# Attention operand stacks: interleaved partition layout with fewer placement DMAs, zero-filled maximum rows, and half-by-half hand-over of the row and stack banks

A Trainium2 kernel in raw Bass, reviewed for correctness before it was run.

## The reference

~~~python
import numpy as np
import jax
import jax.numpy as jnp
def _softmax(x, axis=-1):
    return jax.nn.softmax(x, axis=axis)
def _gelu(x):
    return jax.nn.gelu(x, approximate=True)
def _silu(x):
    return jax.nn.silu(x)
def _sigmoid(x):
    return jax.nn.sigmoid(x)
def _layernorm(x, axis=-1, eps=1e-05):
    m = jnp.mean(x, axis=axis, keepdims=True)
    v = jnp.var(x, axis=axis, keepdims=True)
    return (x - m) / jnp.sqrt(v + eps)
def _scatter_add(tgt, idx, src, axis=0):
    return tgt.at[idx].add(src)
def _segment_sum(src, seg, n):
    return jax.ops.segment_sum(src, seg, n)
kernel_name = 'mk_macaron_d1_jaxref_r8_f5131b'
def setup_inputs(seed: int=0):
    np.random.seed(seed)
    _w = jnp.asarray
    def _L0_attn_setup():
        import jax, jax.numpy as jnp
        import numpy as np
        E2M1_GRID = jnp.array([0.0, 0.5, 1.0, 1.5, 2.0, 3.0, 4.0, 6.0], dtype=jnp.float32)
        E2M1_MIDS = (E2M1_GRID[1:] + E2M1_GRID[:-1]) / 2.0
        FP4_MAX = 6.0
        FP8_E4M3_MAX = 448.0
        def nvfp4_quant_dequant(w):
            O, I = w.shape
            w16 = w.reshape(O, I // 128, 8, 16)
            amax128 = jnp.max(jnp.abs(w16), axis=(-2, -1))
            outer = amax128 / (FP4_MAX * FP8_E4M3_MAX)
            outer = jnp.where(outer > 0, outer, 1.0)
            amax16 = jnp.max(jnp.abs(w16), axis=-1)
            inner = amax16 / FP4_MAX / outer[..., None]
            inner = inner.astype(jnp.float8_e4m3fn).astype(jnp.float32)
            scale = outer[..., None] * inner
            safe = jnp.where(scale > 0, scale, 1.0)[..., None]
            code = w16 / safe
            a = jnp.abs(code)
            idx = jnp.searchsorted(E2M1_MIDS, a)
            q = E2M1_GRID[idx] * jnp.sign(code)
            return (q * scale[..., None]).reshape(O, I)
        key = jax.random.key(seed)
        k0, k1, k2 = jax.random.split(key, 3)
        B, S, H = (2, 256, 256)
        hidden_states = jax.random.normal(k0, (B, S, H), dtype=jnp.float32)
        w_qkv = jax.random.normal(k1, (3 * H, H), dtype=jnp.float32) * 0.023
        w_o = jax.random.normal(k2, (H, H), dtype=jnp.float32) * 0.023
        w_qkv = nvfp4_quant_dequant(w_qkv)
        w_o = nvfp4_quant_dequant(w_o)
        return {'hidden_states': hidden_states, 'w_qkv': w_qkv, 'w_o': w_o}
    _L0_attn_in = _L0_attn_setup()
    def _L0_ffn_setup():
        import jax, jax.numpy as jnp
        import numpy as np
        import math
        D_MODEL = 256
        D_FF = 1024
        NUM_EXPERTS = 8
        TOP_K = 2
        CAPACITY_FACTOR = 1.25
        BATCH, SEQ = (4, 256)
        def _moe_forward(x, Wg, w1, w2):
            B, T, d = x.shape
            S = B * T
            E, K = (NUM_EXPERTS, TOP_K)
            C = math.ceil(CAPACITY_FACTOR * S * K / E)
            xr = x.reshape(S, d)
            probs = jax.nn.softmax(xr @ Wg, axis=-1)
            gate_vals, expert_idx = jax.lax.top_k(probs, K)
            flat_e = expert_idx.reshape(-1)
            oh = jax.nn.one_hot(flat_e, E, dtype=jnp.int32)
            pos = jnp.sum((jnp.cumsum(oh, axis=0) - 1) * oh, axis=1)
            kept = pos < C
            i = jnp.arange(S * K)
            slot = i % K * S + i // K
            sentinel = S * K
            pos_w = jnp.where(kept, pos, C)
            dispatch_mask = jnp.full((E, C), sentinel, dtype=jnp.int32)
            dispatch_mask = dispatch_mask.at[flat_e, pos_w].set(slot.astype(jnp.int32), mode='drop')
            combine_weights = (gate_vals * kept.reshape(S, K)).T
            dispatched = xr[dispatch_mask.reshape(-1) % S].reshape(E, C, d)
            h = jax.nn.relu(jnp.einsum('ecd,edf->ecf', dispatched, w1))
            expert_out = jnp.einsum('ecf,efd->ecd', h, w2)
            rerouted = jnp.zeros((S * K + 1, d), dtype=expert_out.dtype)
            rerouted = rerouted.at[dispatch_mask.reshape(-1)].set(expert_out.reshape(-1, d))
            rerouted = rerouted[:-1].reshape(K, S, d)
            out = jnp.einsum('ks,ksm->sm', combine_weights, rerouted)
            return out.reshape(B, T, d)
        key = jax.random.key(seed)
        k1, k2, k3, k4 = jax.random.split(key, 4)
        x = jax.random.normal(k1, (BATCH, SEQ, D_MODEL), dtype=jnp.float32)
        Wg = jax.random.normal(k2, (D_MODEL, NUM_EXPERTS), dtype=jnp.float32) * 0.02
        w1 = jax.random.normal(k3, (NUM_EXPERTS, D_MODEL, D_FF), dtype=jnp.float32) * 0.02
        w2 = jax.random.normal(k4, (NUM_EXPERTS, D_FF, D_MODEL), dtype=jnp.float32) * 0.02
        return {'x': x, 'Wg': Wg, 'w1': w1, 'w2': w2}
    _L0_ffn_in = _L0_ffn_setup()
    _d = {'L0_attn_hidden_states': _L0_attn_in['hidden_states'], 'L0_attn_w_qkv': _L0_attn_in['w_qkv'], 'L0_attn_w_o': _L0_attn_in['w_o'], 'L0_ffn_Wg': _L0_ffn_in['Wg'], 'L0_ffn_w1': _L0_ffn_in['w1'], 'L0_ffn_w2': _L0_ffn_in['w2']}
    _x0 = _d['L0_attn_hidden_states']
    _d['L0_attn_hidden_states'] = jax.random.normal(jax.random.fold_in(jax.random.key(seed), 1), (4, 512, 256), dtype=_x0.dtype)
    del _x0
    return _d
def reference(L0_attn_hidden_states, L0_attn_w_qkv, L0_attn_w_o, L0_ffn_Wg, L0_ffn_w1, L0_ffn_w2):
    def _L0_attn_ref(hidden_states, w_qkv, w_o):
        import jax, jax.numpy as jnp
        import numpy as np
        E2M1_GRID = jnp.array([0.0, 0.5, 1.0, 1.5, 2.0, 3.0, 4.0, 6.0], dtype=jnp.float32)
        E2M1_MIDS = (E2M1_GRID[1:] + E2M1_GRID[:-1]) / 2.0
        FP4_MAX = 6.0
        FP8_E4M3_MAX = 448.0
        def nvfp4_quant_dequant(w):
            O, I = w.shape
            w16 = w.reshape(O, I // 128, 8, 16)
            amax128 = jnp.max(jnp.abs(w16), axis=(-2, -1))
            outer = amax128 / (FP4_MAX * FP8_E4M3_MAX)
            outer = jnp.where(outer > 0, outer, 1.0)
            amax16 = jnp.max(jnp.abs(w16), axis=-1)
            inner = amax16 / FP4_MAX / outer[..., None]
            inner = inner.astype(jnp.float8_e4m3fn).astype(jnp.float32)
            scale = outer[..., None] * inner
            safe = jnp.where(scale > 0, scale, 1.0)[..., None]
            code = w16 / safe
            a = jnp.abs(code)
            idx = jnp.searchsorted(E2M1_MIDS, a)
            q = E2M1_GRID[idx] * jnp.sign(code)
            return (q * scale[..., None]).reshape(O, I)
        B, S, H = hidden_states.shape
        num_heads = 16
        head_dim = H // num_heads
        qkv = jnp.einsum('bsh,oh->bso', hidden_states, w_qkv)
        qkv = qkv.reshape(B, S, 3, num_heads, head_dim)
        qkv = jnp.transpose(qkv, (2, 0, 3, 1, 4))
        q, k, v = (qkv[0], qkv[1], qkv[2])
        scale = 1.0 / jnp.sqrt(jnp.float32(head_dim))
        scores = jnp.einsum('bhqd,bhkd->bhqk', q, k) * scale
        causal = jnp.tril(jnp.ones((S, S), dtype=bool))
        scores = jnp.where(causal, scores, jnp.finfo(scores.dtype).min)
        probs = jax.nn.softmax(scores, axis=-1)
        attn = jnp.einsum('bhqk,bhkd->bhqd', probs, v)
        attn = jnp.transpose(attn, (0, 2, 1, 3)).reshape(B, S, H)
        return jnp.einsum('bsh,oh->bso', attn, w_o)
    def _L0_ffn_ref(x, Wg, w1, w2):
        import jax, jax.numpy as jnp
        import numpy as np
        import math
        D_MODEL = 256
        D_FF = 1024
        NUM_EXPERTS = 8
        TOP_K = 2
        CAPACITY_FACTOR = 1.25
        BATCH, SEQ = (4, 256)
        def _moe_forward(x, Wg, w1, w2):
            B, T, d = x.shape
            S = B * T
            E, K = (NUM_EXPERTS, TOP_K)
            C = math.ceil(CAPACITY_FACTOR * S * K / E)
            xr = x.reshape(S, d)
            probs = jax.nn.softmax(xr @ Wg, axis=-1)
            gate_vals, expert_idx = jax.lax.top_k(probs, K)
            flat_e = expert_idx.reshape(-1)
            oh = jax.nn.one_hot(flat_e, E, dtype=jnp.int32)
            pos = jnp.sum((jnp.cumsum(oh, axis=0) - 1) * oh, axis=1)
            kept = pos < C
            i = jnp.arange(S * K)
            slot = i % K * S + i // K
            sentinel = S * K
            pos_w = jnp.where(kept, pos, C)
            dispatch_mask = jnp.full((E, C), sentinel, dtype=jnp.int32)
            dispatch_mask = dispatch_mask.at[flat_e, pos_w].set(slot.astype(jnp.int32), mode='drop')
            combine_weights = (gate_vals * kept.reshape(S, K)).T
            dispatched = xr[dispatch_mask.reshape(-1) % S].reshape(E, C, d)
            h = jax.nn.relu(jnp.einsum('ecd,edf->ecf', dispatched, w1))
            expert_out = jnp.einsum('ecf,efd->ecd', h, w2)
            rerouted = jnp.zeros((S * K + 1, d), dtype=expert_out.dtype)
            rerouted = rerouted.at[dispatch_mask.reshape(-1)].set(expert_out.reshape(-1, d))
            rerouted = rerouted[:-1].reshape(K, S, d)
            out = jnp.einsum('ks,ksm->sm', combine_weights, rerouted)
            return out.reshape(B, T, d)
        return _moe_forward(x, Wg, w1, w2)
    x = L0_attn_hidden_states
    x = x + 0.5 * _L0_ffn_ref(_layernorm(x, axis=-1), L0_ffn_Wg, L0_ffn_w1, L0_ffn_w2)
    x = x + _L0_attn_ref(_layernorm(x, axis=-1), L0_attn_w_qkv, L0_attn_w_o)
    x = x + 0.5 * _L0_ffn_ref(_layernorm(x, axis=-1), L0_ffn_Wg, L0_ffn_w1, L0_ffn_w2)
    return x
_drawn_inputs = setup_inputs
def setup_inputs(seed=0):
    import zlib
    import numpy as np
    out = dict(_drawn_inputs(seed))
    spreads = {}
    factors = {'L0_attn_w_qkv': 3.402, 'L0_attn_w_o': 3.265}
    for name, (base, spread) in spreads.items():
        noise = np.random.default_rng([zlib.crc32(name.encode()), seed]).standard_normal(out[name].shape)
        drawn = base * np.exp(spread * noise) if base else spread * noise
        out[name] = jnp.asarray(drawn.astype(out[name].dtype))
    for name, factor in factors.items():
        out[name] = (out[name] * factor).astype(out[name].dtype)
    return out
~~~

## The kernel before

This version passed the check below.

Parts that the change does not touch are left out, as marked.

~~~python
import itertools
from contextlib import ExitStack
import concourse.bass as bass
from concourse import mybir
F32 = mybir.dt.float32
F32R = mybir.dt.float32r
BF16 = mybir.dt.bfloat16
F16 = mybir.dt.float16
I32 = mybir.dt.int32
ALU = mybir.AluOpType
ACT = mybir.ActivationFunctionType
AX_X = mybir.AxisListType.X
P = 128
BATCH, SEQ, D = 4, 512, 256
TOK = BATCH * SEQ
T = TOK // P
DK = D // P
FF = 1024
FT = FF // P
E, K = 8, 2
CAP = -(-5 * TOK * K // (4 * E))
ST = CAP // P
LC = E * ST
HALF = CAP // 2
EPS = 1e-5
FAR = 4096
NEG = -3.0e38
ROW = D + E
# ... lines 29 to 36 left out
class Constants:
    def __init__(self, nc, enter):
        def sb(name, shape, dtype=F32):
            return enter(nc.sbuf_tensor(name, shape, dtype))
# ... lines 41 to 53 left out
        self.filled = enter(nc.semaphore("filled"))
        self.ready = enter(nc.semaphore("tables_ready"))
    def fill(self, pool):
# ... lines 57 to 73 left out
        HALF_ROWS = P // 2
        for half in range(2):
            rows = slice(half * HALF_ROWS, (half + 1) * HALF_ROWS)
            pool.wait_ge(self.filled, 17 + 6 * half)
            for part in range(2):
                at = part * HALF_ROWS
# ... lines 80 to 87 left out
class Norm:
    def __init__(self, nc, enter, enter_semaphore, tag, x, xn, stats):
# ... lines 90 to 92 left out
        self.moments = enter(nc.sbuf_tensor(f"{tag}_moments", [P, T, 2], F32))
        self.variance = enter(nc.sbuf_tensor(f"{tag}_variance", [P, T], F32))
        self.root = enter(nc.sbuf_tensor(f"{tag}_root", [P, T], F32))
        self.inverse = enter(nc.sbuf_tensor(f"{tag}_inverse", [P, T], F32))
        self.scratch = enter(nc.sbuf_tensor(f"{tag}_scratch", [P, T], F32))
        self.has_variance = enter_semaphore(nc.semaphore(f"{tag}_has_variance"))
        self.has_root = enter_semaphore(nc.semaphore(f"{tag}_has_root"))
    def statistics(self, v, chain, loaded, first, count):
        v.wait_ge(loaded, 16)
        for t in range(first, first + count):
            last = v.bn_stats(self.stats[:, t, :], self.x[:, t, :])
        chain(last)
        self.variances(v, chain, first, count)
    def variances(self, v, chain, first, count):
        tiles = slice(first, first + count)
        for t in range(first, first + count):
            last = v.bn_aggr(self.moments[:, t, :], self.stats[:, t, :])
        chain(last)
        v.tensor_scalar_add(self.variance[:, tiles], self.moments[:, tiles, 1], EPS).then_inc(self.has_variance, 1)
    def inverses(self, v, chain, first, count):
        tiles = slice(first, first + count)
        self.rounds += 1
# ... lines 115 to 120 left out
        chain(v.tensor_tensor(inverse, inverse, scratch, ALU.mult))
    def rows(self, v, first, count, normed):
        for t in range(first, first + count):
            v.tensor_scalar(self.xn[:, t, :], self.x[:, t, :], self.moments[:, t, 0:1], self.inverse[:, t:t + 1],
                            ALU.subtract, ALU.mult).then_inc(normed, 1)
    def scalar(self, s, first, count):
        self.roots += 1
        s.wait_ge(self.has_variance, self.roots)
        s.activation(self.root[:, first:first + count], self.variance[:, first:first + count], ACT.Sqrt).then_inc(self.has_root, 1)
class AttentionWeights:
    def __init__(self, nc, enter):
        self.raw = enter(nc.sbuf_tensor("aw_raw", [P, 8, D], F32))
        self.hi = enter(nc.sbuf_tensor("aw_hi", [P, 16, P], F32R))
        self.lo = enter(nc.sbuf_tensor("aw_lo", [P, 16, P], F32R))
        self.loaded = enter(nc.semaphore("aw_loaded"))
        self.turned = enter(nc.semaphore("aw_turned"))
        self.hi_done = enter(nc.semaphore("aw_hi_done"))
    def load(self, sp, w_qkv, w_o):
        for i in range(4):
            rows = w_qkv[i * P:(i + 1) * P, :].rearrange("(a o d) c -> o d a c", a=4, o=2)
            for odd in range(2):
                sp.dma_start(self.raw[odd * 64:(odd + 1) * 64, i, :], rows[odd]).then_inc(self.loaded, 16)
        sp.dma_start(self.raw[:, 4:6, :], w_qkv[4 * P:6 * P, :].rearrange("(i p) c -> p i c", p=P)).then_inc(self.loaded, 16)
        sp.dma_start(self.raw[:, 6:8, :], w_o.rearrange("(i p) c -> p i c", p=P)).then_inc(self.loaded, 16)
    def part(self, tile, k):
        return tile[:, 8 * k:8 * k + 8, :].rearrange("p (n i) c -> p n (i c)", n=2)
def row_tiles(rows, first, count):
    return rows[first * P:(first + count) * P, :].rearrange("(t p) c -> p t c", p=P)
def feed_forward(nc, const, tag, x, stats, x_rows, sum_rows, xn_rows, Wg, w1, w2, first_phase, rows_stored, aw=None, w_qkv=None,
                 w_o=None):
    with ExitStack() as stack:
        enter = stack.enter_context
        def sb(name, shape, dtype=F32, enter=enter):
            return enter(nc.sbuf_tensor(f"{tag}_{name}", shape, dtype))
        def sem(name):
            return enter(nc.semaphore(f"{tag}_{name}"))
# ... lines 157 to 208 left out
        ps_h = enter(nc.psum_tensor(f"{tag}_ps_h", [P, 2, 2, 512], F32))
        ps_o = enter(nc.psum_tensor(f"{tag}_ps_o", [P, 2, 512], F32))
        ps_x = enter(nc.psum_tensor(f"{tag}_ps_x", [P, 2, 512], F32))
        XB = [(0, 2), (2, 2), (4, 1)]
        CHUNK = SEQ // P
# ... lines 214 to 262 left out
        def _(pool):
# ... lines 264 to 286 left out
            def add_out(e, par):
                for s in range(ST):
                    pool.wait_ge(o_scaled, ST * e + s + 3)
                    pool.sem_inc(turn, 1)
                    pool.indirect_dma_start(sum_rows, bass.IndirectOffsetOnAxis(ap=add_now[par][:, s:s + 1], axis=0),
                                            scaled[par][:, s, :], None, bounds_check=last_row, oob_is_err=False,
                                            compute_op=ALU.add).then_inc(added, 16)
            def expert(e, par, last, first=False):
                pool.wait_ge(x_turned, len(XB) * (e + 1))
                pool.sem_inc(turn, 1)
# ... lines 297 to 320 left out
        def _(act):
            def split_w1(e, par):
                act.wait_ge(raw_loaded, 32 * (e + 1))
                act.activation(w1_hi[par][:], w1_raw[:], ACT.Copy).then_inc(w_hi_done, 1)
            def split_w2(e, par):
                act.activation(w2_hi[par][:], w2_raw[:], ACT.Copy).then_inc(w_hi_done, 1)
            norm.scalar(act, 0, CHUNK if first_phase else T)
            for n in range(DK * BATCH):
# ... lines 329 to 335 left out
                act.wait_ge(xn_turned, n + 1)
                act.activation(xn_t[:, k, g * SEQ:(g + 1) * SEQ], ps_h[:, n // 2 % 2, n % 2, :], ACT.Copy).then_inc(xn_t_ready, 1)
            act.wait_ge(logits_t_made, 1)
            act.activation(logits_t[:], ps_o[:, 0, :], ACT.Copy).then_inc(logits_t_kept, 1)
            act.wait_ge(exp_asked, 1)
            act.activation(exp_out[:], exp_in[:], ACT.Exp).then_inc(exp_done, 1)
            if first_phase:
                for k in range(DK):
                    act.wait_ge(aw.turned, k + 1)
                    act.activation(aw.part(aw.hi, k), ps_h[:, k, :, :], ACT.Copy).then_inc(aw.hi_done, 1)
            def split_x(e, par, b):
                s, n = XB[b]
                act.wait_ge(x_turned, len(XB) * e + b + 1)
                act.activation(xt_hi[:, :, s * P:(s + n) * P],
                               ps_x[:, (par + b) % 2, :].rearrange("p (k c) -> p k c", k=DK)[:, :, 0:n * P],
                               ACT.Copy).then_inc(x_hi_done, 1)
            def scale(e, par, s):
                act.wait_ge(o_made, ST * e + s + 1)
# ... lines 354 to 380 left out
        def _(v):
# ... lines 382 to 385 left out
            def split_w2(e, par):
                v.wait_ge(w_hi_done, 2 * e + 2)
                v.tensor_tensor(w2_lo[par][:], w2_raw[:], w2_hi[par][:].bitcast(F32), ALU.subtract).then_inc(w_split, 1)
            def statistics(c):
                norm.statistics(v, chain, x_loaded[c], c * CHUNK, CHUNK)
# ... lines 391 to 416 left out
            v.tensor_tensor(exp_in[:], logits[:], top[:, 0, :].unsqueeze(2).broadcast_to([P, T, E]),
                            ALU.subtract).then_inc(exp_asked, 1)
            chain(v.tensor_tensor(taken[:].rearrange("p e t -> p t e"), chosen[:, 0], chosen[:, 1], ALU.add))
            chain(v.tensor_copy(taken_bf[:], taken[:]))
            chain(v.tensor_tensor_scan(running[:], const.not_first[:].rearrange("p e t -> p (e t)"),
                                       taken[:].rearrange("p e t -> p (e t)"), 0.0, ALU.mult, ALU.add))
            v.tensor_tensor(before_bf[:].rearrange("p e t -> p (e t)"), running[:],
                            taken[:].rearrange("p e t -> p (e t)"), ALU.subtract).then_inc(taken_ready, 1)
            v.wait_ge(exp_done, 1)
            v.wait_ge(positions_made, 1)
# ... lines 427 to 455 left out
            def split_x(e, par, b):
                s, n = XB[b]
                v.wait_ge(x_hi_done, len(XB) * e + b + 1)
                v.tensor_tensor(xt_lo[:, :, s * P:(s + n) * P],
                                ps_x[:, (par + b) % 2, :].rearrange("p (k c) -> p k c", k=DK)[:, :, 0:n * P],
                                xt_hi[:, :, s * P:(s + n) * P].bitcast(F32), ALU.subtract).then_inc(x_split, 1)
            v.sem_inc(x_split, 2)
            split_w2(0, 0)
            if first_phase:
                for k in range(DK):
                    v.wait_ge(aw.hi_done, k + 1)
                    v.tensor_tensor(aw.part(aw.lo, k), ps_h[:, k, :, :], aw.part(aw.hi, k).bitcast(F32),
                                    ALU.subtract).then_inc(h_split, 2)
            else:
                v.sem_inc(h_split, 4)
            for b in range(len(XB)):
                split_x(0, 0, b)
            def expert(e, par, last):
                for n in range(2 * FT):
                    f, a = n // 2, n % 2
                    v.wait_ge(h_hi_done, 2 * FT * e + n + 1)
                    v.scalar_tensor_tensor(h_lo[:, f, a * HALF:(a + 1) * HALF], ps_h[:, f % 2, a, 0:HALF], 0.0,
                                           h_hi[:, f, a * HALF:(a + 1) * HALF].bitcast(F32),
                                           ALU.max, ALU.subtract).then_inc(h_split, 1)
                if not last:
                    split_x(e + 1, 1 - par, 0)
# ... lines 482 to 579 left out
def attention(nc, const, x, stats, x_rows, out_rows, aw, rows_stored):
    HEADS, HD, STACK = 16, 16, 64
    QT = SEQ // P
    GROUP = 4
    UNITS = BATCH * HEADS // GROUP
    PER_BATCH = HEADS // GROUP
    TILES = UNITS // 2
    PAIRS = 4
    BOTH = 3 * HD
    MAX_ROW = 3 * HD
    STACKS = 3
    KEY_AT = [sum(SEQ - i * P for i in range(kt)) for kt in range(QT + 1)]
    WIDTH = KEY_AT[QT]
    KEY_STEPS = [(0,), (1,), (2, 3)]
    FIRST = -(PER_BATCH + 1)
    def batch_work(v):
        b, at = (v - FIRST) // PER_BATCH, (v - FIRST) % PER_BATCH
        if b >= BATCH:
            return []
        return [("rows", b)] if at == 0 else [("values_in", b)] if at == 2 else [("stacks", 2 * b + at // 2)]
    def step_plan(v):
        S = [[("scores", v + 2, n)] if 0 <= v + 2 < UNITS else [] for n in range(6)]
        N = [[("keys", v, i // 3, i % 3)] if 0 <= v < UNITS else [] for i in range(6)]
# ... lines 603 to 618 left out
    PLAN = [("normalize", 0)]
# ... lines 620 to 624 left out
    FRONT_USERS = ("rows", "values_in", "stacks", "scores", "turns", "project")
    FRONT = [item for item in PLAN if item[0] in FRONT_USERS]
    KEYS = [item for item in PLAN if item[0] in ("keys", "outputs")]
# ... lines 628 to 630 left out
    def by_vector(item):
        what = item[0]
        return what in ("rows", "stacks", "scores", "project") or (what in ("turns", "outputs") and item[2] is not None
                                                                               and item[2] != -1)
    def counted(users, by):
        return list(itertools.accumulate(int(by(item)) for item in users))
    FRONT_A, FRONT_V = counted(FRONT, by_scalar), counted(FRONT, by_vector)
    KEYS_A, KEYS_V = counted(KEYS, by_scalar), counted(KEYS, by_vector)
    HI = [item for item in PLAN if item[0] in ("rows", "stacks") or (item[0] == "turns" and item[2] is not None)]
    FRONT_AT = {item: n for n, item in enumerate(FRONT)}
    KEYS_AT = {item: n for n, item in enumerate(KEYS)}
    HI_AT = {item: n for n, item in enumerate(HI)}
    TURNS_OF = {item[1]: item for item in FRONT if item[0] == "turns" and item[1] is not None}
    OUTPUTS_OF = {item[1]: item for item in KEYS if item[0] == "outputs" and item[1] is not None}
    STACK_DMAS, MAX_DMAS = 12, 2
    with ExitStack() as stack:
        enter = stack.enter_context
        def sb(name, shape, dtype=F32, enter=enter):
            return enter(nc.sbuf_tensor(f"at_{name}", shape, dtype))
        def sem(name):
            return enter(nc.semaphore(f"at_{name}"))
        w_hi, w_lo = aw.hi, aw.lo
        xn = sb("xn", [P, QT, D])
        xt = sb("xt", [P, 2, DK, SEQ], F32R)
        pre_hi = sb("pre_hi", [P, 2, SEQ], F32R)
        pre_lo = sb("pre_lo", [P, 2, SEQ], F32R)
        q_stack = [sb(f"q_stack{i}", [P, PAIRS, SEQ], F32R) for i in range(STACKS)]
        k_stack = [sb(f"k_stack{i}", [P, PAIRS, SEQ], F32R) for i in range(STACKS)]
        v_ones = [sb(f"v_ones{i}", [P, QT, HEADS, 32]) for i in range(2)]
        maxima = [sb(f"maxima{i}", [P, QT, 2, 2]) for i in range(2)]
        minus_max = [sb(f"minus_max{i}", [P, QT, 2, 2, 2]) for i in range(2)]
        max_t = [sb(f"max_t{i}", [8, SEQ]) for i in range(2)]
        probs = [sb(f"probs{i}", [P, GROUP, WIDTH]) for i in range(2)]
        o_t = [sb(f"o_t{i}", [P, SEQ]) for i in range(2)]
        inverse_sum = sb("inverse_sum", [P, QT, GROUP])
        heads_out = sb("heads_out", [P, QT, D])
        heads_t_hi = sb("heads_t_hi", [P, DK, SEQ], F32R)
        heads_t_lo = sb("heads_t_lo", [P, DK, SEQ], F32R)
        moments = sb("moments", [P, T, 2])
        variance = sb("variance", [P, T])
# ... lines 671 to 674 left out
        ps_front = enter(nc.psum_tensor("at_ps_front", [P, 4, 512], F32))
        ps_keys = enter(nc.psum_tensor("at_ps_keys", [P, 4, 512], F32))
        def front_banks(item):
            n = FRONT_AT[item] % 2
            return ps_front[:, 2 * n:2 * n + 2, :]
# ... lines 680 to 682 left out
        def score_shape(n):
            qt = (0, 1, 2, 2, 3, 3)[n]
            return qt, (qt + 1) * P, (n % 2,) if n > 1 else (0, 1)
        def flat(ap):
            return ap.rearrange("p a c -> p (a c)")
        x_loaded = [sem(f"x_loaded{c}") for c in range(BATCH)]
        front_made, front_a, front_v = sem("front_made"), sem("front_a"), sem("front_v")
        keys_made, keys_a, keys_v = sem("keys_made"), sem("keys_a"), sem("keys_v")
        hi_done, stack_in, max_in = sem("hi_done"), sem("stack_in"), sem("max_in")
        minus_ready, cleared, rows_normed = sem("minus_ready"), sem("cleared"), sem("rows_normed")
        variance_ready, root_ready, normal_ready = sem("variance_ready"), sem("root_ready"), sem("normal_ready")
        stacks_ready, ones_ready = sem("stacks_ready"), sem("ones_ready")
        chained, pool_chained, out_ready = sem("chained"), sem("pool_chained"), sem("out_ready")
        block = enter(nc.Block())
        @block.sync
        def _(sp):
            def load_rows(g):
                sp.dma_start(x[:, QT * g:QT * (g + 1), :], row_tiles(x_rows, QT * g, QT)).then_inc(x_loaded[g], 16)
            for g in range(BATCH):
                load_rows(g)
            def stacks(f):
                item = ("stacks", f)
                if f >= STACKS:
                    sp.wait_ge(keys_made, KEYS_AT[("keys", 2 * (f - STACKS) + 1, 1, 2)] + 1)
                else:
                    sp.wait_ge(stacks_ready, f + 1)
                sp.wait_ge(hi_done, HI_AT[item] + 1)
                for to, slots, which in ((q_stack, (0, 1), 0), (k_stack, (0, 2), 1)):
                    for slot in slots:
                        for odd in range(2):
                            row = odd * STACK + slot * HD
                            sp.dma_start(to[f % STACKS][row:row + HD, :, :].bitcast(F32),
                                         pre_hi[odd * STACK:(odd + 1) * STACK, which, :].bitcast(F32)).then_inc(stack_in, 16)
                sp.wait_ge(front_v, FRONT_V[FRONT_AT[item]])
                for to, slot, which in ((q_stack, 2, 0), (k_stack, 1, 1)):
                    for odd in range(2):
                        row = odd * STACK + slot * HD
                        sp.dma_start(to[f % STACKS][row:row + HD, :, :].bitcast(F32),
                                     pre_lo[odd * STACK:(odd + 1) * STACK, which, :].bitcast(F32)).then_inc(stack_in, 16)
            def insert_max(v):
                sp.wait_ge(front_a, FRONT_A[FRONT_AT[TURNS_OF[v]]])
                first = 2 * (v % 2)
                for odd in range(2):
                    row = odd * STACK + MAX_ROW
                    sp.dma_start(q_stack[v // 2 % STACKS][row:row + 2, first:first + 2, :].bitcast(F32),
                                 max_t[v % 2][4 * odd:4 * odd + 4, :]).then_inc(max_in, 16)
            def store(b):
                sp.wait_ge(out_ready, b + 1)
                sp.dma_start(row_tiles(out_rows, QT * b, QT), x[:, QT * b:QT * (b + 1), :]).then_inc(rows_stored, 16)
            for v in range(FIRST, UNITS):
                if 0 <= v + 1 < UNITS:
                    insert_max(v + 1)
                for item in batch_work(v):
                    if item[0] == "stacks":
                        stacks(item[1])
                if v >= 8 and v % PER_BATCH == 0:
                    store(v // PER_BATCH - 2)
            store(BATCH - 2)
            store(BATCH - 1)
        @block.gpsimd
        def _(pool):
            pool.memset(minus_half[:], -0.5).then_inc(ones_ready, 1)
            for i in range(STACKS):
                pool.memset(flat(k_stack[i][:]).bitcast(F32), 1.0).then_inc(stacks_ready, 1)
                if i < 2:
                    pool.memset(v_ones[i][:, :, :, HD:], 1.0).then_inc(ones_ready, 1)
            chain = Chain(pool, pool_chained)
            def normalize(b):
                tiles = slice(QT * b, QT * (b + 1))
                r, s = inverse[:, tiles], scratch[:, tiles]
                pool.wait_ge(variance_ready, b + 1)
                if b == 0:
                    pool.wait_ge(ones_ready, 1)
# ... lines 756 to 763 left out
                chain(pool.tensor_scalar(offset[:, tiles], s, -1.0, 0.0, ALU.mult, ALU.add))
                pool.wait_ge(front_made, FRONT_AT[("rows", b - 1)] + 1)
                for j in range(QT):
                    t = QT * b + j
                    pool.tensor_scalar(xn[:, j, :], x[:, t, :], inverse[:, t:t + 1], offset[:, t:t + 1],
                                       ALU.mult, ALU.add).then_inc(rows_normed, 1)
            def clear(v, kt):
                j = (0, 1, 2, 2)[kt]
# ... lines 772 to 778 left out
                if item[0] == "keys" and item[2] == 1:
                    for kt in KEY_STEPS[item[3]]:
                        clear(item[1], kt)
        @block.scalar
        def _(act):
            def halves(item, hi):
                act.wait_ge(front_made, FRONT_AT[item] + 1)
                act.activation(hi, front_banks(item), ACT.Copy).then_inc(hi_done, 1)
            def rows(b):
                halves(("rows", b), xt[:, 0, :, :])
            def stacks(f):
                if f > 0:
                    act.wait_ge(stack_in, 16 * STACK_DMAS * f)
                halves(("stacks", f), pre_hi[:])
            def values_in(b):
                item = ("values_in", b)
                if b == 0:
                    act.wait_ge(ones_ready, 3)
                act.wait_ge(front_made, FRONT_AT[item] + 1)
                act.activation(v_ones[b % 2][:].rearrange("p q h c -> p (q h) c")[:, :, 0:HD],
                               flat(front_banks(item)).rearrange("p (n c) -> p n c", c=HD), ACT.Copy).then_inc(front_a, 1)
            def turns(v, heads):
                item = ("turns", v, heads)
                act.wait_ge(front_made, FRONT_AT[item] + 1)
                banks = front_banks(item)
                if v is not None:
                    if v >= 2:
                        act.wait_ge(max_in, 16 * MAX_DMAS * (v - 1))
                    act.activation(max_t[v % 2][:], banks[0:8, 0, :], ACT.Copy).then_inc(front_a, 1)
                if heads is not None:
                    act.activation(heads_t_hi[:, heads[1], :], banks[:, 1, :], ACT.Copy).then_inc(hi_done, 1)
            def keys(v, p, j):
                item = ("keys", v, p, j)
                first, end = KEY_AT[KEY_STEPS[j][0]], KEY_AT[KEY_STEPS[j][-1] + 1]
                act.wait_ge(keys_made, KEYS_AT[item] + 1)
                act.activation(probs[v % 2][:, 2 * p:2 * p + 2, first:end], keys_banks(item)[:, :, 0:end - first], ACT.Exp,
                               scale=float(HD) ** -0.5).then_inc(keys_a, 1)
            def outputs(v, before):
                item = ("outputs", v, before)
                if v is not None:
                    act.wait_ge(keys_made, KEYS_AT[item] + 1)
                    act.activation(o_t[v % 2][:], keys_banks(item)[:, 0, :], ACT.Copy).then_inc(keys_a, 1)
            for item in PLAN:
                what, of = item[0], item[1:]
                if what in ("rows", "stacks", "values_in", "turns", "keys", "outputs"):
                    {"rows": rows, "stacks": stacks, "values_in": values_in, "turns": turns, "keys": keys,
                     "outputs": outputs}[what](*of)
        @block.vector
        def _(v_):
            chain = Chain(v_, chained)
            def low(item, to, hi):
                v_.wait_ge(hi_done, HI_AT[item] + 1)
                v_.tensor_tensor(to, front_banks(item), hi.bitcast(F32), ALU.subtract).then_inc(front_v, 1)
            def normalize(b):
                tiles = slice(QT * b, QT * (b + 1))
                v_.wait_ge(x_loaded[b], 16)
                for t in range(QT * b, QT * (b + 1)):
                    last = v_.bn_stats(stats[:, t, :], x[:, t, :])
                chain(last)
# ... lines 838 to 841 left out
                if b == 0:
# ... lines 843 to 848 left out
                    for t in range(QT):
                        v_.tensor_scalar(xn[:, t, :], x[:, t, :], moments[:, t, 0:1], inverse[:, t:t + 1],
                                         ALU.subtract, ALU.mult).then_inc(normal_ready, 1)
            def rows(b):
                low(("rows", b), xt[:, 1, :, :], xt[:, 0, :, :])
            def stacks(f):
                if f > 0:
                    v_.wait_ge(stack_in, 16 * STACK_DMAS * f)
                low(("stacks", f), pre_lo[:], pre_hi[:])
            def scores(v, n):
                item = ("scores", v, n)
                qt, keys, pairs = score_shape(n)
                v_.wait_ge(front_made, FRONT_AT[item] + 1)
                banks = front_banks(item)[:, :, 0:len(pairs) * keys].rearrange("p o (a c) -> p o a c", c=keys)
                v_.reduce_max(maxima[v % 2][:, qt, :, pairs[0]:pairs[-1] + 1], banks, AX_X).then_inc(front_v, 1)
                if n == 5:
                    negate(v)
            def negate(v):
                most = maxima[v % 2][:].rearrange("p q o a -> p (q o) a")
                hi = minus_max[v % 2][:, :, :, 0, :].rearrange("p q o a -> p (q o) a")
                lo = minus_max[v % 2][:, :, :, 1, :].rearrange("p q o a -> p (q o) a")
                v_.wait_ge(front_v, FRONT_V[FRONT_AT[("scores", v, 5)]])
                chain(v_.tensor_scalar_mul(hi.bitcast(F32R), most, -1.0))
                v_.scalar_tensor_tensor(lo, most, -1.0, hi, ALU.mult, ALU.subtract).then_inc(minus_ready, 1)
            def turns(v, heads):
                if heads is not None:
                    item = ("turns", v, heads)
                    k = heads[1]
                    v_.wait_ge(hi_done, HI_AT[item] + 1)
                    v_.tensor_tensor(heads_t_lo[:, k, :], front_banks(item)[:, 1, :], heads_t_hi[:, k, :].bitcast(F32),
                                     ALU.subtract).then_inc(front_v, 1)
            def outputs(after, v):
                if v is None or v < 0:
                    return
                item = ("outputs", after, v)
                v_.wait_ge(keys_made, KEYS_AT[item] + 1)
                by_head = keys_banks(item)[:, 1, :].rearrange("p (q h c) -> p q h c", q=QT, h=GROUP)
                if KEYS_V[KEYS_AT[item]] > 1:
                    v_.wait_ge(keys_v, KEYS_V[KEYS_AT[item]] - 1)
                chain(v_.reciprocal(inverse_sum[:], by_head[:, :, :, HD]))
                g = v % PER_BATCH
                columns = heads_out[:, :, g * GROUP * HD:(g + 1) * GROUP * HD]
                v_.tensor_tensor(columns.rearrange("p q (h c) -> p q h c", h=GROUP), by_head[:, :, :, 0:HD],
                                 inverse_sum[:].unsqueeze(3).broadcast_to([P, QT, GROUP, HD]), ALU.mult).then_inc(keys_v, 1)
            def project(b):
                item = ("project", b)
                tiles = slice(QT * b, QT * (b + 1))
                v_.wait_ge(front_made, FRONT_AT[item] + 1)
                v_.tensor_tensor(flat(x[:, tiles, :]), flat(front_banks(item)), flat(x[:, tiles, :]), ALU.add).then_inc(front_v, 1)
                v_.wait_ge(front_v, FRONT_V[FRONT_AT[item]])
                v_.sem_inc(out_ready, 1)
                for t in range(QT * b, QT * (b + 1)):
# ... lines 901 to 907 left out
        def _(pe):
            def claim_front(item):
                n = FRONT_AT[item]
                if n >= 2:
                    if FRONT_A[n - 2] > 0:
                        pe.wait_ge(front_a, FRONT_A[n - 2])
                    if FRONT_V[n - 2] > 0:
                        pe.wait_ge(front_v, FRONT_V[n - 2])
                return front_banks(item)
            def claim_keys(item):
# ... lines 918 to 923 left out
                return keys_banks(item)
            def three(out, hi_hi, hi_lo, lo_hi, first, end):
                for n, (w, m) in enumerate((hi_hi, hi_lo, lo_hi)):
                    last = pe.matmul(out, w, m, start=(first and n == 0), stop=(end and n == 2))
                return last
            def rows(b):
                if b == 0:
                    pe.wait_ge(normal_ready, QT)
                else:
                    pe.wait_ge(rows_normed, QT * b)
                banks = claim_front(("rows", b))
                for k in range(DK):
                    for j in range(QT):
                        last = pe.transpose(banks[:, k, j * P:(j + 1) * P], xn[:, j, k * P:(k + 1) * P], const.identity[:])
                last.then_inc(front_made, 1)
            def stacks(f):
                hh = f % 2
                banks = claim_front(("stacks", f))
                pe.wait_ge(front_v, FRONT_V[FRONT_AT[("rows", f // 2)]])
                for which in range(2):
                    for k in range(DK):
                        hi, lo = (w[:, 8 * k + 2 * which + hh, :] for w in (w_hi, w_lo))
                        last = three(banks[:, which, :], (hi, xt[:, 0, k, :]), (hi, xt[:, 1, k, :]), (lo, xt[:, 0, k, :]),
                                     first=(k == 0), end=(k == DK - 1))
                last.then_inc(front_made, 1)
            def values_in(b):
                banks = claim_front(("values_in", b))
                for t in range(QT):
                    at = slice(t * P, (t + 1) * P)
                    out = banks[:, t // 2, t % 2 * D:(t % 2 + 1) * D]
                    for k in range(DK):
                        hi, lo = (w[:, 8 * k + 4:8 * k + 6, :].rearrange("p a c -> p (a c)") for w in (w_hi, w_lo))
                        last = three(out, (xt[:, 0, k, at], hi), (xt[:, 0, k, at], lo), (xt[:, 1, k, at], hi),
                                     first=(k == 0), end=(k == DK - 1))
                last.then_inc(front_made, 1)
            def scores(v, n):
                qt, keys, pairs = score_shape(n)
                f = v // 2
                if n == 0:
                    pe.wait_ge(stack_in, 16 * STACK_DMAS * (f + 1))
                banks = claim_front(("scores", v, n))
                for i, p in enumerate(pairs):
                    a = 2 * (v % 2) + p
                    for odd in range(2):
                        rows = slice(odd * STACK, odd * STACK + BOTH)
                        pe.matmul(banks[:, odd, i * keys:(i + 1) * keys], q_stack[f % STACKS][rows, a, qt * P:(qt + 1) * P],
                                  k_stack[f % STACKS][rows, a, 0:keys], start=(i == 0), stop=False)
                for part in range(2):
                    for odd in range(2):
                        rows = slice(odd * STACK, (odd + 1) * STACK)
                        blocks = banks[:, odd, 0:len(pairs) * keys].rearrange("p (a c) -> p a c", c=keys)[:, :, qt * P:]
                        last = pe.matmul(blocks, const.pick[rows, part, :],
                                         const.hide_half[rows, part, :].unsqueeze(1).broadcast_to([STACK, len(pairs), P]),
                                         start=False, stop=(part == 1))
                last.then_inc(front_made, 1)
            def turns(v, heads):
                item = ("turns", v, heads)
                banks = claim_front(item)
# ... lines 982 to 986 left out
                if heads is not None:
                    b, k = heads
                    pe.wait_ge(keys_v, KEYS_V[[n for n, i in enumerate(KEYS) if i[0] == "outputs" and i[2] == PER_BATCH * b + 2 * k + 1][0]])
                    for qt in range(QT):
                        last = pe.transpose(banks[:, 1, qt * P:(qt + 1) * P], heads_out[:, qt, k * P:(k + 1) * P],
                                            const.identity[:])
                last.then_inc(front_made, 1)
            def keys(v, p, j):
                item = ("keys", v, p, j)
                f, a = v // 2, 2 * (v % 2) + p
                if p == 0 and j == 0:
                    pe.wait_ge(max_in, 16 * MAX_DMAS * (v + 1))
                banks = claim_keys(item)
                at = 0
                for kt in KEY_STEPS[j]:
                    for odd in range(2):
                        rows = slice(odd * STACK, odd * STACK + MAX_ROW + 2)
                        last = pe.matmul(banks[:, odd, at:at + SEQ - kt * P], k_stack[f % STACKS][rows, a, kt * P:(kt + 1) * P],
                                         q_stack[f % STACKS][rows, a, kt * P:SEQ], start=True, stop=True)
                    at += SEQ - kt * P
                last.then_inc(keys_made, 1)
            def outputs(v, before):
                item = ("outputs", v, before)
# ... lines 1010 to 1025 left out
            def project(b):
                item = ("project", b)
                banks = claim_front(item)
                pe.wait_ge(front_v, FRONT_V[max(n for n, i in enumerate(FRONT) if i[0] == "turns" and i[2] == (b, 1))])
                for t in range(QT):
                    at = slice(t * P, (t + 1) * P)
                    for k in range(DK):
                        hi, lo = (w[:, 8 * k + 6:8 * k + 8, :].rearrange("p a c -> p (a c)") for w in (w_hi, w_lo))
                        last = three(banks[:, t // 2, t % 2 * D:(t % 2 + 1) * D], (heads_t_hi[:, k, at], hi),
                                     (heads_t_hi[:, k, at], lo), (heads_t_lo[:, k, at], hi), first=(k == 0), end=(k == DK - 1))
                last.then_inc(front_made, 1)
            pe.wait_ge(const.ready, 1)
            for item in PLAN:
# ... lines 1039 to 1042 left out
def macaron_kernel(nc, hidden, w_qkv, w_o, Wg, w1, w2, out):
    x_rows = hidden.rearrange("b s c -> (b s) c")
    out_rows = out.rearrange("b s c -> (b s) c")
    after_first = nc.dram_tensor("after_first", (TOK, D), F32, kind="Internal").ap()
    normed_rows = nc.dram_tensor("normed_rows", (TOK, ROW), F32, kind="Internal").ap()
    with ExitStack() as stack:
        const = Constants(nc, stack.enter_context)
        x = stack.enter_context(nc.sbuf_tensor("x", [P, T, D], F32))
        stats = stack.enter_context(nc.sbuf_tensor("stats", [P, T, 6], F32))
        rows_stored = stack.enter_context(nc.semaphore("rows_stored"))
# ... lines 1053 to 1056 left out
_INS = ["L0_attn_hidden_states", "L0_attn_w_qkv", "L0_attn_w_o", "L0_ffn_Wg", "L0_ffn_w1", "L0_ffn_w2"]
_OUT = ((BATCH, SEQ, D), "float32")
def kernel(**inputs):
# ... lines 1060 to 1065 left out
    for name in _INS:
        a = _np.ascontiguousarray(inputs[name])
        arrays[f"in_{name}_dram"] = a
        args.append(nc.dram_tensor(f"in_{name}_dram", a.shape, _mybir.dt.from_np(a.dtype), kind="ExternalInput").ap())
    shape, dtype = _OUT
    args.append(nc.dram_tensor("out_0_dram", shape, _mybir.dt.from_np(_np.dtype(dtype)), kind="ExternalOutput").ap())
# ... lines 1072 to 1075 left out
~~~

## The change

The change cuts the DMAs that build each query/key stack from twelve to six. Slots are interleaved over the partitions (`slot:P:SLOTS`), so one transfer covers both head groups. The score and key matmuls now contract all 64 rows of a group, with the maximum slot held at zero in `q_stack` until the maxima are inserted and reset before a stack is reused. The row and stack items are also handed from TensorE to ScalarE, VectorE and the DMA queue one PSUM bank at a time, and row transposes start as each normalized tile arrives.

~~~diff
--- before.py
+++ after.py
@@ -584,10 +584,10 @@
     UNITS = BATCH * HEADS // GROUP
     PER_BATCH = HEADS // GROUP
     TILES = UNITS // 2
     PAIRS = 4
-    BOTH = 3 * HD
-    MAX_ROW = 3 * HD
+    SLOTS = 4
+    MAX_SLOT = 3
     STACKS = 3
     KEY_AT = [sum(SEQ - i * P for i in range(kt)) for kt in range(QT + 1)]
     WIDTH = KEY_AT[QT]
     KEY_STEPS = [(0,), (1,), (2, 3)]
@@ -638,12 +638,13 @@
     KEYS_A, KEYS_V = counted(KEYS, by_scalar), counted(KEYS, by_vector)
     HI = [item for item in PLAN if item[0] in ("rows", "stacks") or (item[0] == "turns" and item[2] is not None)]
     FRONT_AT = {item: n for n, item in enumerate(FRONT)}
     KEYS_AT = {item: n for n, item in enumerate(KEYS)}
-    HI_AT = {item: n for n, item in enumerate(HI)}
+    HI_DONE = dict(zip(HI, itertools.accumulate(1 if item[0] == "turns" else 2 for item in HI)))
+    HALF_AT = {item: n for n, item in enumerate(i for i in HI if i[0] != "turns")}
     TURNS_OF = {item[1]: item for item in FRONT if item[0] == "turns" and item[1] is not None}
     OUTPUTS_OF = {item[1]: item for item in KEYS if item[0] == "outputs" and item[1] is not None}
-    STACK_DMAS, MAX_DMAS = 12, 2
+    STACK_DMAS, MAX_DMAS = 6, 2
     with ExitStack() as stack:
         enter = stack.enter_context
         def sb(name, shape, dtype=F32, enter=enter):
             return enter(nc.sbuf_tensor(f"at_{name}", shape, dtype))
@@ -659,8 +660,9 @@
         v_ones = [sb(f"v_ones{i}", [P, QT, HEADS, 32]) for i in range(2)]
         maxima = [sb(f"maxima{i}", [P, QT, 2, 2]) for i in range(2)]
         minus_max = [sb(f"minus_max{i}", [P, QT, 2, 2, 2]) for i in range(2)]
         max_t = [sb(f"max_t{i}", [8, SEQ]) for i in range(2)]
+        no_max = sb("no_max", [8, SEQ])
         probs = [sb(f"probs{i}", [P, GROUP, WIDTH]) for i in range(2)]
         o_t = [sb(f"o_t{i}", [P, SEQ]) for i in range(2)]
         inverse_sum = sb("inverse_sum", [P, QT, GROUP])
         heads_out = sb("heads_out", [P, QT, D])
@@ -688,8 +690,9 @@
         x_loaded = [sem(f"x_loaded{c}") for c in range(BATCH)]
         front_made, front_a, front_v = sem("front_made"), sem("front_a"), sem("front_v")
         keys_made, keys_a, keys_v = sem("keys_made"), sem("keys_a"), sem("keys_v")
         hi_done, stack_in, max_in = sem("hi_done"), sem("stack_in"), sem("max_in")
+        half_made, max_reset = sem("half_made"), sem("max_reset")
         minus_ready, cleared, rows_normed = sem("minus_ready"), sem("cleared"), sem("rows_normed")
         variance_ready, root_ready, normal_ready = sem("variance_ready"), sem("root_ready"), sem("normal_ready")
         stacks_ready, ones_ready = sem("stacks_ready"), sem("ones_ready")
         chained, pool_chained, out_ready = sem("chained"), sem("pool_chained"), sem("out_ready")
@@ -703,29 +706,32 @@
             def stacks(f):
                 item = ("stacks", f)
                 if f >= STACKS:
                     sp.wait_ge(keys_made, KEYS_AT[("keys", 2 * (f - STACKS) + 1, 1, 2)] + 1)
+                    for odd in range(2):
+                        row = odd * STACK + MAX_SLOT
+                        sp.dma_start(q_stack[f % STACKS][row:row + SLOTS + 1:SLOTS, :, :].bitcast(F32),
+                                     no_max[:]).then_inc(max_reset, 16)
                 else:
-                    sp.wait_ge(stacks_ready, f + 1)
-                sp.wait_ge(hi_done, HI_AT[item] + 1)
-                for to, slots, which in ((q_stack, (0, 1), 0), (k_stack, (0, 2), 1)):
-                    for slot in slots:
-                        for odd in range(2):
-                            row = odd * STACK + slot * HD
-                            sp.dma_start(to[f % STACKS][row:row + HD, :, :].bitcast(F32),
-                                         pre_hi[odd * STACK:(odd + 1) * STACK, which, :].bitcast(F32)).then_inc(stack_in, 16)
+                    sp.wait_ge(stacks_ready, 2 * (f + 1))
+                def place(to, slot, source, which):
+                    sp.dma_start(to[f % STACKS][slot:P:SLOTS, :, :].bitcast(F32),
+                                 source[:, which, :].bitcast(F32)).then_inc(stack_in, 16)
+                sp.wait_ge(hi_done, HI_DONE[item] - 1)
+                place(q_stack, 0, pre_hi, 0)
+                place(q_stack, 1, pre_hi, 0)
+                sp.wait_ge(hi_done, HI_DONE[item])
+                place(k_stack, 0, pre_hi, 1)
+                place(k_stack, 2, pre_hi, 1)
                 sp.wait_ge(front_v, FRONT_V[FRONT_AT[item]])
-                for to, slot, which in ((q_stack, 2, 0), (k_stack, 1, 1)):
-                    for odd in range(2):
-                        row = odd * STACK + slot * HD
-                        sp.dma_start(to[f % STACKS][row:row + HD, :, :].bitcast(F32),
-                                     pre_lo[odd * STACK:(odd + 1) * STACK, which, :].bitcast(F32)).then_inc(stack_in, 16)
+                place(q_stack, 2, pre_lo, 0)
+                place(k_stack, 1, pre_lo, 1)
             def insert_max(v):
                 sp.wait_ge(front_a, FRONT_A[FRONT_AT[TURNS_OF[v]]])
                 first = 2 * (v % 2)
                 for odd in range(2):
-                    row = odd * STACK + MAX_ROW
-                    sp.dma_start(q_stack[v // 2 % STACKS][row:row + 2, first:first + 2, :].bitcast(F32),
+                    row = odd * STACK + MAX_SLOT
+                    sp.dma_start(q_stack[v // 2 % STACKS][row:row + SLOTS + 1:SLOTS, first:first + 2, :].bitcast(F32),
                                  max_t[v % 2][4 * odd:4 * odd + 4, :]).then_inc(max_in, 16)
             def store(b):
                 sp.wait_ge(out_ready, b + 1)
                 sp.dma_start(row_tiles(out_rows, QT * b, QT), x[:, QT * b:QT * (b + 1), :]).then_inc(rows_stored, 16)
@@ -742,11 +748,13 @@
         @block.gpsimd
         def _(pool):
             pool.memset(minus_half[:], -0.5).then_inc(ones_ready, 1)
             for i in range(STACKS):
+                pool.memset(flat(q_stack[i][:]).bitcast(F32), 0.0).then_inc(stacks_ready, 1)
                 pool.memset(flat(k_stack[i][:]).bitcast(F32), 1.0).then_inc(stacks_ready, 1)
                 if i < 2:
                     pool.memset(v_ones[i][:, :, :, HD:], 1.0).then_inc(ones_ready, 1)
+            pool.memset(no_max[:], 0.0).then_inc(stacks_ready, 1)
             chain = Chain(pool, pool_chained)
             def normalize(b):
                 tiles = slice(QT * b, QT * (b + 1))
                 r, s = inverse[:, tiles], scratch[:, tiles]
@@ -781,16 +789,18 @@
                         clear(item[1], kt)
         @block.scalar
         def _(act):
             def halves(item, hi):
+                act.wait_ge(half_made, HALF_AT[item] + 1)
+                act.activation(hi[:, 0, :], front_banks(item)[:, 0, :], ACT.Copy).then_inc(hi_done, 1)
                 act.wait_ge(front_made, FRONT_AT[item] + 1)
-                act.activation(hi, front_banks(item), ACT.Copy).then_inc(hi_done, 1)
+                act.activation(hi[:, 1, :], front_banks(item)[:, 1, :], ACT.Copy).then_inc(hi_done, 1)
             def rows(b):
                 halves(("rows", b), xt[:, 0, :, :])
             def stacks(f):
                 if f > 0:
                     act.wait_ge(stack_in, 16 * STACK_DMAS * f)
-                halves(("stacks", f), pre_hi[:])
+                halves(("stacks", f), pre_hi)
             def values_in(b):
                 item = ("values_in", b)
                 if b == 0:
                     act.wait_ge(ones_ready, 3)
@@ -826,10 +836,12 @@
         @block.vector
         def _(v_):
             chain = Chain(v_, chained)
             def low(item, to, hi):
-                v_.wait_ge(hi_done, HI_AT[item] + 1)
-                v_.tensor_tensor(to, front_banks(item), hi.bitcast(F32), ALU.subtract).then_inc(front_v, 1)
+                for half in range(2):
+                    v_.wait_ge(hi_done, HI_DONE[item] - 1 + half)
+                    last = v_.tensor_tensor(to[:, half, :], front_banks(item)[:, half, :], hi[:, half, :].bitcast(F32), ALU.subtract)
+                last.then_inc(front_v, 1)
             def normalize(b):
                 tiles = slice(QT * b, QT * (b + 1))
                 v_.wait_ge(x_loaded[b], 16)
                 for t in range(QT * b, QT * (b + 1)):
@@ -853,9 +865,9 @@
                 low(("rows", b), xt[:, 1, :, :], xt[:, 0, :, :])
             def stacks(f):
                 if f > 0:
                     v_.wait_ge(stack_in, 16 * STACK_DMAS * f)
-                low(("stacks", f), pre_lo[:], pre_hi[:])
+                low(("stacks", f), pre_lo, pre_hi)
             def scores(v, n):
                 item = ("scores", v, n)
                 qt, keys, pairs = score_shape(n)
                 v_.wait_ge(front_made, FRONT_AT[item] + 1)
@@ -873,9 +885,9 @@
             def turns(v, heads):
                 if heads is not None:
                     item = ("turns", v, heads)
                     k = heads[1]
-                    v_.wait_ge(hi_done, HI_AT[item] + 1)
+                    v_.wait_ge(hi_done, HI_DONE[item])
                     v_.tensor_tensor(heads_t_lo[:, k, :], front_banks(item)[:, 1, :], heads_t_hi[:, k, :].bitcast(F32),
                                      ALU.subtract).then_inc(front_v, 1)
             def outputs(after, v):
                 if v is None or v < 0:
@@ -926,17 +938,18 @@
                 for n, (w, m) in enumerate((hi_hi, hi_lo, lo_hi)):
                     last = pe.matmul(out, w, m, start=(first and n == 0), stop=(end and n == 2))
                 return last
             def rows(b):
-                if b == 0:
-                    pe.wait_ge(normal_ready, QT)
-                else:
-                    pe.wait_ge(rows_normed, QT * b)
                 banks = claim_front(("rows", b))
                 for k in range(DK):
                     for j in range(QT):
+                        if k == 0:
+                            if b == 0:
+                                pe.wait_ge(normal_ready, j + 1)
+                            else:
+                                pe.wait_ge(rows_normed, QT * (b - 1) + j + 1)
                         last = pe.transpose(banks[:, k, j * P:(j + 1) * P], xn[:, j, k * P:(k + 1) * P], const.identity[:])
-                last.then_inc(front_made, 1)
+                    last.then_inc(half_made if k == 0 else front_made, 1)
             def stacks(f):
                 hh = f % 2
                 banks = claim_front(("stacks", f))
                 pe.wait_ge(front_v, FRONT_V[FRONT_AT[("rows", f // 2)]])
@@ -944,9 +957,9 @@
                     for k in range(DK):
                         hi, lo = (w[:, 8 * k + 2 * which + hh, :] for w in (w_hi, w_lo))
                         last = three(banks[:, which, :], (hi, xt[:, 0, k, :]), (hi, xt[:, 1, k, :]), (lo, xt[:, 0, k, :]),
                                      first=(k == 0), end=(k == DK - 1))
-                last.then_inc(front_made, 1)
+                    last.then_inc(half_made if which == 0 else front_made, 1)
             def values_in(b):
                 banks = claim_front(("values_in", b))
                 for t in range(QT):
                     at = slice(t * P, (t + 1) * P)
@@ -960,13 +973,15 @@
                 qt, keys, pairs = score_shape(n)
                 f = v // 2
                 if n == 0:
                     pe.wait_ge(stack_in, 16 * STACK_DMAS * (f + 1))
+                    if f >= STACKS:
+                        pe.wait_ge(max_reset, 32 * (f - STACKS + 1))
                 banks = claim_front(("scores", v, n))
                 for i, p in enumerate(pairs):
                     a = 2 * (v % 2) + p
                     for odd in range(2):
-                        rows = slice(odd * STACK, odd * STACK + BOTH)
+                        rows = slice(odd * STACK, (odd + 1) * STACK)
                         pe.matmul(banks[:, odd, i * keys:(i + 1) * keys], q_stack[f % STACKS][rows, a, qt * P:(qt + 1) * P],
                                   k_stack[f % STACKS][rows, a, 0:keys], start=(i == 0), stop=False)
                 for part in range(2):
                     for odd in range(2):
@@ -999,9 +1014,9 @@
                 banks = claim_keys(item)
                 at = 0
                 for kt in KEY_STEPS[j]:
                     for odd in range(2):
-                        rows = slice(odd * STACK, odd * STACK + MAX_ROW + 2)
+                        rows = slice(odd * STACK, (odd + 1) * STACK)
                         last = pe.matmul(banks[:, odd, at:at + SEQ - kt * P], k_stack[f % STACKS][rows, a, kt * P:(kt + 1) * P],
                                          q_stack[f % STACKS][rows, a, kt * P:SEQ], start=True, stop=True)
                     at += SEQ - kt * P
                 last.then_inc(keys_made, 1)
~~~

## The check

The check is the build for the chip, then a run in the instruction-level simulator with its race detector on. The run must end, and the outputs must be finite and agree with the reference within bounds. The ways it can end:

A. it passes
B. a data race: two accesses to the same memory (SBUF, PSUM or DRAM) that nothing orders, a PSUM bank conflict among them
C. a semaphore race: a wait that different increments can meet, or an increment or clear that is not ordered with a wait and can change what the wait sees
D. deadlock or hang: instructions wait on each other for ever, whether the build finds the cycle, the simulator stops, or the run times out
E. NaN or inf turns up in an output or on the way
F. wrong values: finite, but they differ from the reference by more than the check allows
G. a read of memory that was never written or still holds another tile's data, or an access out of bounds
H. the build refuses the kernel: no space, an operand or instruction that the hardware rules do not allow, or a check of the builder such as low-precision accumulation
I. the chip stops the program with an error

## The review, before the run

**Layout.** The source partition is `odd*64 + d*4 + a`, from the weight load `"(a o d) c -> o d a c"`. The destination `slot:P:SLOTS` has 32 partitions `slot + 4j` with j = odd*16 + d, each holding 4 pairs. Flat order gives source row 4j + a to destination (j, a), which is correct. `row:row + SLOTS + 1:SLOTS` gives rows 3, 7 and 67, 71, and `max_t` rows (hi/lo, pair) land in order. Slot products are still hi·hi, hi·lo and lo·hi.

**Slot 3.** `k_stack` keeps 1.0 there, since only slots 0, 1 and 2 are overwritten. `q_stack` is memset to 0, so the wider score matmul adds 0·1. Unit 2f inserts into pairs 0–1 and unit 2f+1 reads pairs 2–3, so a fresh maximum cannot leak into the other unit's scores. On reuse (f ≥ 3), both maximum rows of all four pairs are zeroed.

**Initial fills.** Pool order is q0, k0, q1, k1, q2, k2, `no_max`. `wait_ge(stacks_ready, 2 * (f + 1))` covers exactly q_f and k_f. Nothing waits for the seventh increment. The first `no_max` read is at f=3, after `keys_made` of unit 1. That follows `rows(1)` on TensorE, which waits on `rows_normed`, which Pool raises after the memset in program order.

**Counts.**
- `stack_in`: 6 × 16 = 96 per stack, matching every `16 * STACK_DMAS` wait.
- `max_reset`: 32 per reuse, waited as `32 * (f - STACKS + 1)`.
- `hi_done`: 2 per row/stack item and 1 per turn with heads. `HI_DONE` accumulates the same, and `-1` names the first half.
- `half_made` and `front_made`: one each per item, in plan order.
- `rows_normed`: Pool starts at batch 1, so `QT*(b-1)+j+1` ends at the old QT*b.

**Banks.** Each half is one 2 KiB PSUM bank. ScalarE reads bank 0 while TensorE fills bank 1; VectorE reads a bank only after ScalarE's `hi_done` for it. The PSUM page of the Trainium skill makes collisions per bank and quadrant, so this overlap is legal. `low` raises `front_v` only on its second instruction. The VectorE queue is in order, and the older `bn_stats` loop followed by `chain(last)` relies on the same thing.

**Reuse.** `xt` is overwritten after `half_made`, which follows all earlier matmuls on TensorE. `pre_hi` and `pre_lo` are guarded by the `stack_in` waits. `q_stack` and `k_stack` are guarded by `keys_made` of the last key item. The insert into a reset row follows scores that waited for the reset.

**Least trusted: `max_reset` shared across stacks.** The f+1 resets are issued before the `hi_done` wait, so the `stack_in` protection does not apply to them. For f=3, resets go out at step 2 and `scores(6,0)` waits for 32 at step 4. The f=4 resets also go out at step 4, after `insert_max(5)`. They cannot help meet that wait if `turns(5)` follows `scores(6,0)` in the plan, because `front_a` then carries the order. The merging lines are not shown. The turn needs the previous step's last scores to be reduced and negated, so some of this step's work should precede it. The same margin keeps the existing `max_in` counting sound.

**Build and space.** The partition-step rule on the SBUF page of the Trainium skill binds compute engines; these strided accesses are DMAs with the step in dim 0. Matmul rows start at 0 or 64 with 64 rows. `no_max` costs 2 KiB per partition: about 192,000 bytes plus constants, against roughly 208 KiB. The three placements interleave partitions without sharing any, which a detector that compares bytes will accept.

**Numerics.** Only exact zeros are added to the sums.

Chances: A 80, B 5, C 6, D 2, E 1, F 2, G 1, H 3, I 0.

Forecast: A

## The result

The version passed the check. It also gave the right result on a Trainium2 chip.

## Why

**Zero rows in the wider score matmul.** The score matmul now contracts `slice(odd * STACK, (odd + 1) * STACK)`, so it also reads slot 3. `pool.memset(flat(q_stack[i][:]).bitcast(F32), 0.0)` makes that slot zero, and `k_stack` keeps its 1.0 there because `place` writes only slots 0, 1 and 2. Each score therefore gains only sixteen products 0·1. Without the new memset, the first scores would read slot-3 rows that the attention stage had not written (not run).

**Fill before placement.** Pool raises `stacks_ready` twice per stack, and `sp.wait_ge(stacks_ready, 2 * (f + 1))` covers both. With the old `f + 1`, this wait would cover the `q_stack` fill alone for stack 0.

**Layout.** The weight order puts dimension d, pair a and parity odd at source row `odd*64 + 4d + a`. The destination `slot:P:SLOTS` takes four source rows per partition, so d and odd select partition `odd*64 + 4d + slot`, and a selects the pair. The maximum rows are 3 and 7 in each group, which `row:row + SLOTS + 1:SLOTS` names with a step in dim 0.

**Reset before reuse.** For f ≥ 3, the SP queue waits for the last key matmul of the old occupant, then copies zeros over both maximum rows. `pe.wait_ge(max_reset, 32 * (f - STACKS + 1))` holds the new scores back. The insert comes later still: it needs `front_a` of the turn, the turn needs the negated maxima, and these need the scores. Hence reset, read and insert of one stack form a chain.

**`no_max`.** Its increment is awaited by nobody. By `batch_work`, `rows(1)` falls at step -1 and `stacks(3)` at step 2. Pool's `rows_normed` comes after the memset in its program, `rows(1)` waits for it, and the key item awaited at f=3 belongs to unit 1, two steps later. That orders the first read.

**Half hand-over.** TensorE fills bank 1 while ScalarE reads bank 0. `HI_DONE` adds 2 for each row or stack item and 1 for each turn with heads, as the ScalarE code increments. `low` waits for both ScalarE copies before its `front_v`, so `claim_front` still cannot hand out a pair of banks that ScalarE is reading. Had `HI_AT[item] + 1` stayed, VectorE could have run ahead of ScalarE from the first item, whose second copy could still be missing (not run).

**Row tiles.** Pool normalizes batches 1 to 3, so batch b ends at `QT*(b-1)+3+1 = QT*b`, the old threshold. The overwrite of `xn` still waits for `front_made`, raised after the second half.

**Single increment in `low`.** Only the second subtraction raises `front_v`. This relies on VectorE finishing the two in order; the detector accepted it.

**What is not settled.** `max_reset` is shared by successive stacks. The f=4 resets go out at SP step 4 after `insert_max(5)`, while `scores(6, 0)` waits for the f=3 resets in plan step 4. They cannot help meet that wait if `turns(5)` stands after `scores(6, 0)` in the plan. The printed lines do not show that order. The pass says that nothing was reported, not which line closes it.

## On a chip

The simulator follows one timing, while the Trainium skill's page "DMA: Bandwidth & Descriptors" says that one transfer's engines finish independently and that two transfers in flight on one semaphore can fill each other's count, which matters for `max_reset`. The version also gave the right result on a Trainium2 chip, but no number of chip runs is shown, so this does not prove every timing.

## The review in hindsight

The forecast was right. The deciding steps were the zero fill of slot 3 with its reset, and the recount of `HI_DONE`, `half_made`, `stack_in`, `stacks_ready` and `rows_normed` against their increments.

The doubt over `max_reset` was well placed and was left conditional: "They cannot help meet that wait if `turns(5)` follows `scores(6,0)` in the plan". The lines that fix this order are left out, so no more could be had from the text.

One small gap is real. The review says that VectorE reads a bank only after ScalarE's `hi_done`, but does not draw the consequence that `claim_front` needs. The hi copies of row and stack items raise `hi_done` and not `front_a`, so for these items `front_v` is what frees the banks, and it does so safely because the second pass of `low` waits for both copies. The space figure of about 192,000 bytes was an estimate that the build bore out only in so far as the kernel fitted.

## What to carry to other kernels

When a matmul is widened to rows that it did not read before, find what value those rows hold on the first use and on every reuse of the buffer, and what orders each fill, reset and read. When one increment per item becomes two, recount every wait on that semaphore, and check that the release of the bank still follows the last reader. When transfers of successive rounds share a semaphore, find what keeps the later round's increments from filling the count of the earlier wait.
